# A change to a kernel

A Trainium2 kernel in Tile for eight cores. Each change is traced through the code before it is run; then its result is given, and at the end why.

## The inputs

From the reference program:

~~~python
kernel_name = 'mk_flamingo_gated_d1_seqx_r4_ab5aec'
~~~

The reference program's inputs, by name, type and shape, before any split over the cores:

~~~text
x: bfloat16 [4, 512, 512]
ctx_2048: bfloat16 [4, 1024, 512]
g_xattn: bfloat16 [1]
g_ffn: bfloat16 [1]
L0_xattn_wq: bfloat16 [512, 512]
L0_xattn_bq: bfloat16 [512]
L0_xattn_wkv: bfloat16 [1024, 512]
L0_xattn_bkv: bfloat16 [1024]
L0_xattn_wp: bfloat16 [512, 512]
L0_xattn_bp: bfloat16 [512]
L0_ffn_gate_w: bfloat16 [512, 1536]
L0_ffn_up_w: bfloat16 [512, 1536]
L0_ffn_down_w: bfloat16 [1536, 512]
L0_ffn_gate_scale: bfloat16 [1536]
L0_ffn_up_scale: bfloat16 [1536]
L0_ffn_down_scale: bfloat16 [512]
~~~

## The kernel

This version passes the check below. Lines that stand in the diff are not repeated here, as marked.

~~~python
from contextlib import ExitStack
import concourse.bass as bass
from concourse import mybir
from concourse.libnrt import PhysicalAddress, get_dma_mask_from_physical
from concourse.masks import make_identity
from concourse.replica_groups import logical_to_physical_core_id
FP = mybir.dt.float32
BF = mybir.dt.bfloat16
U16 = mybir.dt.uint16
I32 = mybir.dt.int32
ACT = mybir.ActivationFunctionType
ALU = mybir.AluOpType
AX = mybir.AxisListType
PSUM = bass.MemoryType.PSUM
SUM_LO, SUM_HI = 1e-20, 1e25
MAGIC = 12582912.0
SCALE = 1.0 / (32.0 ** 0.5)
ALL8 = ("core_a", "core_b", "hbm")
BATCH = ("core_a", "core_b")
def input_shard_spec():
    return {
        "x": (BATCH, "hbm", None),
        "ctx_2048": (BATCH, "hbm", None),
        "L0_xattn_wq": ("hbm", None),
        "L0_xattn_bq": ("hbm",),
        "L0_xattn_wp": (ALL8, None),
        "L0_ffn_gate_w": (BATCH, "hbm"),
        "L0_ffn_up_w": (BATCH, "hbm"),
        "L0_ffn_down_w": (None, ALL8),
        "L0_ffn_gate_scale": ("hbm",),
        "L0_ffn_up_scale": ("hbm",),
        "L0_ffn_down_scale": (ALL8,),
    }
def _phys(arm, r):
    return logical_to_physical_core_id(arm.logical - arm.logical % 8 + r, arm.node_id_4)
def _target(arm, r):
    ph = _phys(arm, r)
    pa = PhysicalAddress.from_phys(ph, node_id=arm.node_id_4)
    return dict(
        pid=pa.pnc,
        routing_id=pa.rid,
        dma_engine_mask=get_dma_mask_from_physical(arm.pa.phys, ph),
    )
def _count(arm, src, dst):
    return bin(get_dma_mask_from_physical(_phys(arm, src), _phys(arm, dst))).count("1")
def kernel(tc, ins, outs):
    nc = tc.nc
    out = outs[0]
    V, S, G, T = nc.vector, nc.scalar, nc.gpsimd, nc.tensor
    POOL = mybir.EngineType.Pool
    with ExitStack() as st:
        sb = st.enter_context(tc.tile_pool(name="sb", bufs=1))
        wk = st.enter_context(tc.tile_pool(name="wk", bufs=2))
        pp = st.enter_context(tc.tile_pool(name="pp", bufs=4))
        ps = st.enter_context(tc.tile_pool(name="ps", bufs=1, space=PSUM))
        def s_tile():
            return ps.tile([128, 2, 512], FP, tag="s", bufs=2, name="s")
        def b_tile(dt=FP):
            return ps.tile([128, 512] if dt == FP else [128, 1024], dt, tag="b", bufs=3, name="b")
        ctx_sb = sb.tile([128, 4, 512], BF, name="ctx_sb")
        cv = ins["ctx_2048"].rearrange("a (t p) c -> p (a t) c", p=128)
# ... lines 62 to 103 stand in the diff
        ident = sb.tile([128, 128], BF, name="ident")
# ... lines 105 to 127 stand in the diff
        land2 = [sb.tile([128, 8, 512], BF, name=f"land2{t}") for t in range(2)]
        bad1 = sb.tile([1, 16], FP, name="bad1")
# ... lines 130 to 140 stand in the diff
                cc.remote_dma(dst[:], src[:], remote_sem=sem, **_target(arm, me ^ 1))
                cc.wait_inc(sem, _count(arm, me ^ 1, me), acquire=[dst[:]])
        def transpose4(dst, src_blocks, copier):
            n = src_blocks[0].shape[0]
            p = b_tile(BF)
            for k in range(4):
                T.transpose(p[:, k * n:(k + 1) * n], src_blocks[k], ident[:n, :n])
            copier(dst, p[:, 0:4 * n].rearrange("p (k n) -> p k n", k=4))
        def vcopy(o, i):
            V.tensor_copy(o, i)
        def acopy(o, i):
            S.activation(o, i, ACT.Copy)
        def ctx_tile(t):
            transpose4(ctxS[:, :, t * 128:(t + 1) * 128], [ctx_sb[:, t, k * 128:(k + 1) * 128] for k in range(4)], acopy)
        def ln_stats(src, tag):
            stt = wk.tile([128, 6], FP, name=f"st{tag}", tag="bnst")
            V.bn_stats(stt[:], src)
            mv = sb.tile([128, 2], FP, name=f"mv{tag}")
            V.bn_aggr(mv[:], stt[:])
            ve = sb.tile([128, 1], FP, name=f"ve{tag}")
            V.tensor_scalar(ve[:], mv[:, 1:2], 1e-5, None, op0=ALU.add)
# ... lines 162 to 184 stand in the diff
            iv = sb.tile([128, 1], FP, name=f"iv{t}")
            V.reciprocal(iv[:], sx[:])
# ... lines 187 to 210 stand in the diff
        G.memset(vS[:, :, :, 32:33], 1.0)
        def ctx_rhs(half, k):
            return (ctxS, ctxR)[half][:, k, :]
        def k_proj(j, half, act):
            p = b_tile()
            for k in range(4):
                T.matmul(p[:], wkvT[:, k, j * 128:(j + 1) * 128], ctx_rhs(half, k), start=(k == 0), stop=(k == 3))
            o = kT[j][:, half * 512:(half + 1) * 512]
            if act:
                S.activation(o, p[:], ACT.Identity, bias=bkf[:, j:j + 1])
            else:
                V.tensor_scalar(o, p[:], bkf[:, j:j + 1], None, op0=ALU.add)
        def q_proj(j, slot):
            src = (xT[0], xR[0], xR[1], xT[1])[slot]
            p = b_tile()
# ... lines 226 to 256 stand in the diff
            V.tensor_scalar(sw[:], am[:], 1.0 / 127.0, 1e-8, op0=ALU.mult, op1=ALU.max)
            iv = sb.tile([64, 1], FP, name="wpiv")
# ... lines 259 to 272 stand in the diff
            sl, hp, half = tiles[n]
            j, r0 = hp // 2, (hp % 2) * 64
            s = s_tile()
            for kk in range(4):
                for hh in range(2):
                    r = r0 + 32 * hh
                    T.matmul(s[:, hh, kk * 128:(kk + 1) * 128],
                             kT[j][r:r + 32, half * 512 + kk * 128: half * 512 + (kk + 1) * 128],
                             qT[j][r:r + 32, sl, :], start=True, stop=True, tile_position=(r, 0))
            s_of[n] = s
        def ex(n):
# ... lines 284 to 294 stand in the diff
                    T.matmul(op[:, hd, :], p[:, hh, kk * 128:(kk + 1) * 128], vS[:, half * 4 + kk, hd, :],
                             start=(n % 8 == 0 and hh == 0 and kk == 0), stop=(half == 1 and kk == 3), skip_group_check=True)
        sums = sb.tile([128, 4, 8], FP, name="sums")
        def check_sums():
            ok = sb.tile([128, 32], FP, name="ok")
            fl = sums[:].rearrange("p s h -> p (s h)")
            V.tensor_scalar(ok[:], fl, SUM_LO, None, op0=ALU.is_ge)
            V.scalar_tensor_tensor(ok[:], fl, SUM_HI, ok[:], op0=ALU.is_le, op1=ALU.mult)
            okm = sb.tile([128, 1], FP, name="okm")
# ... lines 304 to 313 stand in the diff
            tot = sb.tile([1, 1], FP, name="tot")
            V.tensor_reduce(tot[:], bad8[:], axis=AX.XY, op=ALU.add)
# ... lines 316 to 332 stand in the diff
                    G.tensor_copy(wpr[:, 2 * i + e, :].rearrange("p (r o) -> p r o", r=8), src[:, :, bass.ds(off, 64)])
        def block(t, own, other, dst, tail, v=""):
            am2 = sb.tile([128, 2], FP, name=f"oam2{v or t}")
            V.tensor_reduce(am2[:, 1:2], other[:], axis=AX.X, op=ALU.max, apply_absolute_value=True)
            V.tensor_reduce(am2[:, 0:1], own[:], axis=AX.X, op=ALU.max, apply_absolute_value=True)
            so = sb.tile([128, 1], FP, name=f"so{v or t}")
            V.tensor_tensor(so[:], am2[:, 0:1], am2[:, 1:2], op=ALU.max)
            V.tensor_scalar(so[:], so[:], 1.0 / 127.0, 1e-8, op0=ALU.mult, op1=ALU.max)
            iv = sb.tile([128, 1], FP, name=f"oiv{v or t}")
            V.reciprocal(iv[:], so[:])
            oq = wk.tile([128, 512], BF, name="oq", tag="xd")
# ... lines 344 to 370 stand in the diff
                tt = wk.tile([128, 512], FP, name="tt", tag="qb")
                V.scalar_tensor_tensor(tt[:], th[:], 1.0, gp, op0=ALU.add, op1=ALU.mult)
                V.tensor_tensor(fu[:, g * 4:(g + 1) * 4, :].rearrange("p c n -> p (c n)"), up, tt[:], op=ALU.mult)
            for g in range(3):
                if tail:
                    s = s_tile()
                    pw = (s[:, 0, :], s[:, 1, :])
                else:
                    pw = (b_tile()[:], b_tile()[:])
                for w, base in ((0, 0), (1, 768)):
                    for c4 in range(4):
# ... lines 382 to 496 stand in the diff
                for half in range(2):
                    T.matmul(s[:, half, :], qT[j][r:r + 32, sl, :], kT[j][r:r + 32, half * 512:(half + 1) * 512],
                             start=True, stop=True, tile_position=(r, 0))
                mx = wk.tile([128, 1], FP, name="mx", tag="mx")
                V.tensor_reduce(mx[:], s[:], axis=AX.XY, op=ALU.max)
                V.tensor_scalar(mx[:], mx[:], -SCALE, None, op0=ALU.mult)
                p = pp.tile([128, 2, 512], BF, name="p", tag="p")
                S.activation(p[:], s[:], ACT.Exp, bias=mx[:], scale=SCALE)
                tp = b_tile(BF)
                for kc in range(8):
                    T.transpose(tp[:, kc * 128:(kc + 1) * 128], p[:, kc // 4, (kc % 4) * 128:(kc % 4 + 1) * 128], ident[:])
                pT = pp.tile([128, 8, 128], BF, name="pT", tag="p")
                V.tensor_copy(pT[:].rearrange("p k q -> p (k q)"), tp[:])
                for kc in range(8):
                    T.matmul(op[:, hd, :], pT[:, kc, :], vS[:, kc, hd, :], start=(kc == 0 and hd == 0), stop=(kc == 7),
# ... lines 512 to 519 stand in the diff
            pair_send(oR2[0], oS2[0], s_p0)
            exact(2, oS2[1][:])
            pair_send(oR2[1], oS2[1], s_p1)
            exact(0, own0[:])
            exact(3, own1[:])
# ... lines 525 to 529 stand in the diff
~~~

## The check

Each version is built for the chip and then run in the instruction-level simulator with its race detector on. The run must end, and the outputs must be finite and agree with the reference within bounds. A version can fail by a data race, a semaphore race, a deadlock, NaN or inf, wrong values, a read of memory that it has not written, or a refusal by the build. The simulator fills memory that was never written with NaN and refuses most reads of bytes that still belong to an earlier tile. Tile gives a tile its slot at its first write; tiles of one tag take their slots in the order in which the code first writes them, while other ready work may be reordered; a deadlock over slots is found when the kernel is built. The race detector takes semaphore waits and drains, with what follows from them, as order. Queue order serves between TensorE's matmuls and transposes, except in the row-tile case below; on another engine it does not order a compute instruction's write after an earlier compute instruction's read, whatever the distance. It also counts as data races, when nothing orders them, two engines on one PSUM bank and 32-partition quadrant, reads included; two matmuls from different row tiles of one tiling mode into one bank and quadrant; and two Pool instructions in which different Q7 cores both read or both write the same 16 partitions, the cores being counted from each operand's start partition. A wait on an engine's compute instruction covers its earlier compute instructions. Most reads of SBUF or PSUM bytes last written under another tensor's name are refused, padding included.

## Change 1, to the kernel above

~~~diff
--- before.py
+++ after.py
@@ -62,42 +62,46 @@
         x_sb = sb.tile([128, 2, 512], BF, name="x_sb")
         xv = ins["x"].rearrange("a (t p) c -> p (a t) c", p=128)
         wq_sb = sb.tile([128, 2, 512], BF, name="wq_sb")
-        wkv_sb = sb.tile([128, 4, 512], BF, name="wkv_sb")
+        wkv_sb = sb.tile([128, 4, 512], BF, name="wkv_sb", tag="wkv_sb")
         S.dma_start(out=ctx_sb[:, 0:2], in_=cv[:, 0:2])
         nc.sync.dma_start(out=x_sb[:, 0], in_=xv[:, 0])
-        nc.sync.dma_start(out=wq_sb[:], in_=ins["L0_xattn_wq"].rearrange("(t p) c -> p t c", p=128))
+        wqv = ins["L0_xattn_wq"].rearrange("(t p) c -> p t c", p=128)
+        nc.sync.dma_start(out=wq_sb[:, 0], in_=wqv[:, 0])
         S.dma_start(out=ctx_sb[:, 2:4], in_=cv[:, 2:4])
         spid = nc.sync.partition_id()
         h256 = (spid % 2) * 256
         wkv = ins["L0_xattn_wkv"]
-        nc.sync.dma_start(out=wkv_sb[:, 0:2], in_=wkv[bass.ds(h256, 256), :].rearrange("(t p) c -> p t c", p=128))
-        nc.sync.dma_start(out=x_sb[:, 1], in_=xv[:, 1])
-        nc.sync.dma_start(out=wkv_sb[:, 2:4], in_=wkv[bass.ds(h256 + 512, 256), :].rearrange("(t p) c -> p t c", p=128))
+        bkv = ins["L0_xattn_bkv"]
         bk_sb = sb.tile([128, 2], BF, name="bk_sb")
-        bkv = ins["L0_xattn_bkv"]
         bq_sb = sb.tile([128, 2], BF, name="bq_sb")
         bv_b = sb.tile([128, 256], BF, name="bv_b")
         bp_b = sb.tile([128, 512], BF, name="bp_b")
         g_b = sb.tile([128, 2], BF, name="g_b")
+        wp_sb = sb.tile([64, 512], BF, name="wp_sb")
+        gud = sb.tile([128, 2304], BF, name="gud")
+        sc_b = sb.tile([128, 1600], BF, name="sc_b")
+        nc.sync.dma_start(out=wkv_sb[:, 0:2], in_=wkv[bass.ds(h256, 256), :].rearrange("(t p) c -> p t c", p=128))
+        nc.sync.dma_start(out=bk_sb[:], in_=bkv[bass.ds(h256, 256)].rearrange("(t p) -> p t", p=128))
         nc.sync.dma_start(out=bq_sb[:], in_=ins["L0_xattn_bq"].rearrange("(t p) -> p t", p=128))
-        nc.sync.dma_start(out=bk_sb[:], in_=bkv[bass.ds(h256, 256)].rearrange("(t p) -> p t", p=128))
-        nc.sync.dma_start(out=bv_b[:], in_=bkv[bass.ds(h256 + 512, 256)].partition_broadcast(128))
-        wp_sb = sb.tile([64, 512], BF, name="wp_sb")
-        nc.sync.dma_start(out=wp_sb[:], in_=ins["L0_xattn_wp"][:, :])
-        gud = sb.tile([128, 2304], BF, name="gud")
+        nc.sync.dma_start(out=wq_sb[:, 1], in_=wqv[:, 1])
+        nc.sync.dma_start(out=wkv_sb[:, 2:4], in_=wkv[bass.ds(h256 + 512, 256), :].rearrange("(t p) c -> p t c", p=128))
+        nc.sync.dma_start(out=x_sb[:, 1], in_=xv[:, 1])
         nc.sync.dma_start(out=gud[:, 0:768], in_=ins["L0_ffn_gate_w"][:, :])
         nc.sync.dma_start(out=gud[:, 768:1536], in_=ins["L0_ffn_up_w"][:, :])
+        nc.sync.dma_start(out=sc_b[:, 0:768], in_=ins["L0_ffn_gate_scale"][:].partition_broadcast(128))
+        nc.sync.dma_start(out=sc_b[:, 768:1536], in_=ins["L0_ffn_up_scale"][:].partition_broadcast(128))
+        nc.sync.dma_start(out=wp_sb[:], in_=ins["L0_xattn_wp"][:, :])
         nc.sync.dma_start(out=gud[:, 1536:2304].rearrange("p (c o) -> p c o", c=12),
                           in_=ins["L0_ffn_down_w"].rearrange("(c p) o -> p c o", p=128))
-        sc_b = sb.tile([128, 1600], BF, name="sc_b")
-        nc.sync.dma_start(out=sc_b[:, 0:768], in_=ins["L0_ffn_gate_scale"][:].partition_broadcast(128))
-        nc.sync.dma_start(out=sc_b[:, 768:1536], in_=ins["L0_ffn_up_scale"][:].partition_broadcast(128))
         nc.sync.dma_start(out=sc_b[:, 1536:1600], in_=ins["L0_ffn_down_scale"][:].partition_broadcast(128))
+        nc.sync.dma_start(out=g_b[:, 1:2], in_=ins["g_ffn"][:].partition_broadcast(128))
+        nc.sync.dma_start(out=g_b[:, 0:1], in_=ins["g_xattn"][:].partition_broadcast(128))
+        nc.sync.dma_start(out=bv_b[:], in_=bkv[bass.ds(h256 + 512, 256)].partition_broadcast(128))
         nc.sync.dma_start(out=bp_b[:], in_=ins["L0_xattn_bp"][:].partition_broadcast(128))
-        nc.sync.dma_start(out=g_b[:, 0:1], in_=ins["g_xattn"][:].partition_broadcast(128))
-        nc.sync.dma_start(out=g_b[:, 1:2], in_=ins["g_ffn"][:].partition_broadcast(128))
-        ms = tc.manual_schedule(engines={mybir.EngineType.PE, mybir.EngineType.Activation})
+        ms = tc.manual_schedule(engines={mybir.EngineType.PE, mybir.EngineType.Activation, mybir.EngineType.DVE})
         ms.__enter__()
+        junk = sb.tile([128, 512], BF, name="junk")
+        V.memset(junk[:], 1.0)
         warm = sb.tile([128, 1], FP, name="warm")
         V.memset(warm[:], 0.0)
         S.activation(warm[:], warm[:], ACT.Tanh)
@@ -105,23 +109,28 @@
         make_identity(nc, ident[:])
         ones = sb.tile([128, 1], BF, name="ones")
         V.memset(ones[:], 1.0)
+        magic = sb.tile([128, 1], FP, name="magic")
+        V.memset(magic[:], MAGIC)
         mhalf = sb.tile([128, 1], FP, name="mhalf")
         V.memset(mhalf[:], -0.5)
         tg = sb.tile([128, 2], FP, name="tg")
         bkf = sb.tile([128, 2], FP, name="bkf")
         bqf = sb.tile([128, 2], FP, name="bqf")
-        G.tensor_copy(bkf[:], bk_sb[:])
-        G.tensor_copy(bqf[:], bq_sb[:])
         ctxS = sb.tile([128, 4, 512], BF, name="ctxS")
         ctxR = sb.tile([128, 4, 512], BF, name="ctxR")
         xT = [sb.tile([128, 4, 128], BF, name=f"xT{t}") for t in range(2)]
         xR = [sb.tile([128, 4, 128], BF, name=f"xR{t}") for t in range(2)]
-        pay = sb.tile([128, 2560], BF, name="pay")
-        allw = sb.tile([128, 8, 2560], BF, name="allw")
+        payp = sb.tile([128, 4, 64], BF, name="payp")
+        payg = sb.tile([128, 1536], BF, name="payg")
+        payd = sb.tile([128, 12, 64], BF, name="payd")
+        allp = sb.tile([128, 8, 256], BF, name="allp")
+        allg = sb.tile([128, 8, 1536], BF, name="allg")
+        alld = sb.tile([128, 8, 768], BF, name="alld")
         oS = [sb.tile([128, 256], BF, name=f"oS{t}") for t in range(2)]
         oR = [sb.tile([128, 256], BF, name=f"oR{t}") for t in range(2)]
         fin = [sb.tile([128, 512], BF, name=f"fin{t}") for t in range(2)]
-        land = [sb.tile([128, 8, 512], BF, name=f"land{t}") for t in range(2)]
+        land0 = sb.tile([128, 8, 512], BF, name="land0")
+        land1 = [sb.tile([128, 8, 256], BF, name=f"land1{t}") for t in range(2)]
         oS2 = [sb.tile([128, 256], BF, name=f"oS2{t}") for t in range(2)]
         oR2 = [sb.tile([128, 256], BF, name=f"oR2{t}") for t in range(2)]
         fin2 = [sb.tile([128, 512], BF, name=f"fin2{t}") for t in range(2)]
@@ -130,11 +139,12 @@
         bad8 = sb.tile([1, 8, 16], FP, name="bad8")
         cc = st.enter_context(tc.collective(
             replica_groups=[list(range(8))],
-            shared_outs=[ctxR[:], xR[0][:], xR[1][:], allw[:], oR[0][:], oR[1][:], land[0][:], land[1][:],
+            shared_outs=[ctxR[:], xR[0][:], xR[1][:], allp[:], allg[:], alld[:], oR[0][:], oR[1][:],
+                         land0[:], land1[0][:], land1[1][:],
                          bad8[:], oR2[0][:], oR2[1][:], land2[0][:], land2[1][:]],
-            sems=13,
+            sems=16,
         ))
-        s_c, s_x0, s_x1, s_w, s_o0, s_o1, s_f0, s_f1, s_bad, s_p0, s_p1, s_g0, s_g1 = cc.sems
+        s_c, s_x0, s_x1, s_wp, s_wg, s_wd, s_o0, s_o1, s_f0, s_f1, s_f2, s_bad, s_p0, s_p1, s_g0, s_g1 = cc.sems
         def pair_send(dst, src, sem):
             for arm in tc.SwitchCoreId([POOL]):
                 me = arm.logical % 8
@@ -162,23 +172,30 @@
             rstd = sb.tile([128, 1], FP, name=f"rstd{tag}")
             G.tensor_tensor(rstd[:], ve[:], mhalf[:], op=ALU.pow)
             return mv[:, 0:1], rstd
-        def quant(dst, src, scl, sx):
+        def quant(dst, src, scl, sx, first=None, rest=None):
+            rest = rest or V
+            n, w = src.shape[0], src.shape[1]
             a = wk.tile([128, 512], FP, name="qa", tag="qa")
-            n = src.shape[0]
-            w = src.shape[1]
-            V.tensor_scalar(a[:n, :w], src, scl, 127.0, op0=ALU.mult, op1=ALU.min)
+            if first is S:
+                S.activation(a[:n, :w], src, ACT.Identity, bias=magic[:n], scale=scl)
+            else:
+                V.tensor_scalar(a[:n, :w], src, scl, MAGIC, op0=ALU.mult, op1=ALU.add)
             b = wk.tile([128, 512], FP, name="qb", tag="qb")
-            V.tensor_scalar(b[:n, :w], a[:n, :w], -127.0, MAGIC, op0=ALU.max, op1=ALU.add)
+            rest.tensor_scalar(b[:n, :w], a[:n, :w], MAGIC + 127.0, MAGIC - 127.0, op0=ALU.min, op1=ALU.max)
             if sx is None:
-                V.tensor_scalar(dst, b[:n, :w], MAGIC, None, op0=ALU.subtract)
+                rest.tensor_scalar(dst, b[:n, :w], MAGIC, None, op0=ALU.subtract)
             else:
-                V.tensor_scalar(dst, b[:n, :w], MAGIC, sx, op0=ALU.subtract, op1=ALU.mult)
-        def x_tile(t):
+                rest.tensor_scalar(dst, b[:n, :w], MAGIC, sx, op0=ALU.subtract, op1=ALU.mult)
+        xst = {}
+        def x_stats(t):
             mean, rstd = ln_stats(x_sb[:, t], f"x{t}")
             xc = wk.tile([128, 512], FP, name="xc", tag="xc")
             V.tensor_scalar(xc[:], x_sb[:, t], mean, None, op0=ALU.subtract)
             am = sb.tile([128, 1], FP, name=f"am{t}")
             V.tensor_reduce(am[:], xc[:], axis=AX.X, op=ALU.max, apply_absolute_value=True)
+            xst[t] = rstd, xc, am
+        def x_quant(t):
+            rstd, xc, am = xst[t]
             sx = sb.tile([128, 1], FP, name=f"sx{t}")
             V.tensor_scalar(sx[:], am[:], rstd[:], 1.0 / 127.0, op0=ALU.mult, op1=ALU.mult)
             V.tensor_scalar(sx[:], sx[:], 1e-8, None, op0=ALU.max)
@@ -187,24 +204,30 @@
             V.tensor_scalar(iv[:], iv[:], rstd[:], None, op0=ALU.mult)
             xd = wk.tile([128, 512], BF, name="xd", tag="xd")
             quant(xd[:], xc[:], iv[:], sx[:])
-            transpose4(xT[t][:], [xd[:, k * 128:(k + 1) * 128] for k in range(4)], vcopy)
+            xst[t] = xd
+        def x_out(t):
+            transpose4(xT[t][:], [xst[t][:, k * 128:(k + 1) * 128] for k in range(4)], vcopy)
             pair_send(xR[t], xT[t], (s_x0, s_x1)[t])
         wqT = sb.tile([128, 4, 256], BF, name="wqT")
-        wqs = []
-        def wq_tile(j):
+        wqs, wqi, wqd = [], [], []
+        def wq_stats(j):
             am = sb.tile([128, 1], FP, name=f"wam{j}")
             V.tensor_reduce(am[:], wq_sb[:, j], axis=AX.X, op=ALU.max, apply_absolute_value=True)
             sw = sb.tile([128, 1], FP, name=f"wqs{j}")
             V.tensor_scalar(sw[:], am[:], 1.0 / 127.0, 1e-8, op0=ALU.mult, op1=ALU.max)
             iv = sb.tile([128, 1], FP, name=f"wiv{j}")
             V.reciprocal(iv[:], sw[:])
-            wd = wk.tile([128, 512], BF, name="wd", tag="xd")
-            quant(wd[:], wq_sb[:, j], iv[:], None)
-            transpose4(wqT[:, :, j * 128:(j + 1) * 128], [wd[:, k * 128:(k + 1) * 128] for k in range(4)], vcopy)
             wqs.append(sw)
+            wqi.append(iv)
+        def wq_quant(j, rest):
+            wd = sb.tile([128, 512], BF, name=f"wd{j}")
+            quant(wd[:], wq_sb[:, j], wqi[j][:], None, S, rest)
+            wqd.append(wd)
+        def wq_out(j):
+            transpose4(wqT[:, :, j * 128:(j + 1) * 128], [wqd[j][:, k * 128:(k + 1) * 128] for k in range(4)], vcopy)
         wkvT = sb.tile([128, 4, 512], BF, name="wkvT")
-        def wkv_tile(t):
-            transpose4(wkvT[:, :, t * 128:(t + 1) * 128], [wkv_sb[:, t, k * 128:(k + 1) * 128] for k in range(4)], acopy)
+        def wkv_tile(t, copier):
+            transpose4(wkvT[:, :, t * 128:(t + 1) * 128], [wkv_sb[:, t, k * 128:(k + 1) * 128] for k in range(4)], copier)
         kT = [sb.tile([128, 1024], BF, name=f"kT{j}") for j in range(2)]
         qT = [sb.tile([128, 4, 128], BF, name=f"qT{j}") for j in range(2)]
         vS = sb.tile([128, 8, 8, 33], BF, name="vS")
@@ -226,31 +249,50 @@
             for k in range(4):
                 T.matmul(p[:, 0:128], wqT[:, k, j * 128:(j + 1) * 128], src[:, k, :], start=(k == 0), stop=(k == 3))
             V.tensor_scalar(qT[j][:, slot, :], p[:, 0:128], wqs[j][:], bqf[:, j:j + 1], op0=ALU.mult, op1=ALU.add)
-        def v_proj(kc):
-            half, kk = kc // 4, kc % 4
+        def v_proj(kp, act):
             p = b_tile()
-            for k in range(4):
-                T.matmul(p[:, 0:256], ctx_rhs(half, k)[:, kk * 128:(kk + 1) * 128], wkvT[:, k, 256:512], start=(k == 0), stop=(k == 3))
-            V.tensor_tensor(vS[:, kc, :, 0:32], p[:, 0:256].rearrange("p (h d) -> p h d", h=8),
-                            bv_b[:].rearrange("p (h d) -> p h d", h=8), op=ALU.add)
-        def prep_weights():
+            for i in range(2):
+                half, kk = kp // 2, (kp % 2) * 2 + i
+                for k in range(4):
+                    T.matmul(p[:, i * 256:(i + 1) * 256], ctx_rhs(half, k)[:, kk * 128:(kk + 1) * 128], wkvT[:, k, 256:512],
+                             start=(k == 0), stop=(k == 3))
+            o = vS[:, 2 * kp:2 * kp + 2, :, 0:32]
+            i = p[:].rearrange("p (c h d) -> p c h d", c=2, h=8)
+            if act:
+                S.activation(o, i, ACT.Copy)
+            else:
+                V.tensor_copy(o, i)
+        def prep_exp():
             eb = sb.tile([128, 2304], U16, name="eb")
-            V.tensor_scalar(eb[:], gud[:].bitcast(U16), 0x7F80, None, op0=ALU.bitwise_and)
             em = eb[:].bitcast(BF)
-            V.tensor_scalar(em, em, 2.0 ** -6, 1.5 * 2.0 ** 20, op0=ALU.max, op1=ALU.mult)
-            for lo, hi in ((0, 768), (768, 1536), (1536, 2304)):
-                E = V if lo == 0 else G
-                t1 = wk.tile([128, 768], FP, name="t1", tag="t1")
-                E.tensor_tensor(t1[:], gud[:, lo:hi], em[:, lo:hi], op=ALU.add)
-                t2 = wk.tile([128, 768], FP, name="t2", tag="t2")
-                E.tensor_tensor(t2[:], t1[:], em[:, lo:hi], op=ALU.subtract)
-                if lo < 1536:
-                    E.tensor_tensor(pay[:, lo:hi], t2[:], sc_b[:, lo:hi], op=ALU.mult)
-                else:
-                    ds2 = sb.tile([128, 64], FP, name="ds2")
-                    V.tensor_scalar(ds2[:], sc_b[:, 1536:1600], tg[:, 1:2], 0.5, op0=ALU.mult, op1=ALU.mult)
-                    G.tensor_tensor(pay[:, lo:hi].rearrange("p (k i) -> p k i", k=12), t2[:].rearrange("p (k i) -> p k i", k=12),
-                                    ds2[:].unsqueeze(1).broadcast_to([128, 12, 64]), op=ALU.mult)
+            for lo, hi in ((0, 1536), (1536, 2304)):
+                V.tensor_scalar(eb[:, lo:hi], gud[:, lo:hi].bitcast(U16), 0x7F80, None, op0=ALU.bitwise_and)
+                V.tensor_scalar(em[:, lo:hi], em[:, lo:hi], 2.0 ** -6, 1.5 * 2.0 ** 20, op0=ALU.max, op1=ALU.mult)
+                yield
+            xst["em"] = em
+        def round_e4m3(E, lo, hi):
+            em = xst["em"]
+            t1 = wk.tile([128, 768], FP, name="t1", tag="t1")
+            E.tensor_tensor(t1[:], gud[:, lo:hi], em[:, lo:hi], op=ALU.add)
+            t2 = wk.tile([128, 768], FP, name="t2", tag="t2")
+            E.tensor_tensor(t2[:], t1[:], em[:, lo:hi], op=ALU.subtract)
+            return t2
+        def bcast(dst, src, sem):
+            inc = cc.remote_dma_broadcast_einops(dst[:], src, remote_sem=sem, repeat="R p f -> S p R f")
+            cc.wait_inc(sem, inc, acquire=[dst[:]])
+        def prep_gate_up():
+            for E, lo in ((V, 0), (G, 768)):
+                t2 = round_e4m3(E, lo, lo + 768)
+                E.tensor_tensor(payg[:, lo:lo + 768], t2[:], sc_b[:, lo:lo + 768], op=ALU.mult)
+            bcast(allg, payg[:], s_wg)
+        def prep_down():
+            t2 = round_e4m3(G, 1536, 2304)
+            ds2 = sb.tile([128, 64], FP, name="ds2")
+            V.tensor_scalar(ds2[:], sc_b[:, 1536:1600], tg[:, 1:2], 0.5, op0=ALU.mult, op1=ALU.mult)
+            G.tensor_tensor(payd[:], t2[:].rearrange("p (k i) -> p k i", k=12),
+                            ds2[:].unsqueeze(1).broadcast_to([128, 12, 64]), op=ALU.mult)
+            bcast(alld, payd[:].rearrange("p k i -> p (k i)"), s_wd)
+        def prep_wp():
             am = sb.tile([64, 1], FP, name="wpam")
             V.tensor_reduce(am[:], wp_sb[:], axis=AX.X, op=ALU.max, apply_absolute_value=True)
             sw = sb.tile([64, 1], FP, name="wps")
@@ -259,14 +301,15 @@
             V.reciprocal(iv[:], sw[:])
             wd = wk.tile([128, 512], BF, name="wd", tag="xd")
             quant(wd[:64], wp_sb[:], iv[:], sw[:])
-            transpose4(pay[:, 2304:2560].rearrange("p (k n) -> p k n", k=4), [wd[:64, k * 128:(k + 1) * 128] for k in range(4)], vcopy)
-            inc = cc.remote_dma_broadcast_einops(allw[:], pay[:], remote_sem=s_w, repeat="R p f -> S p R f")
-            cc.wait_inc(s_w, inc, acquire=[allw[:]])
+            yield 0
+            transpose4(payp[:], [wd[:64, k * 128:(k + 1) * 128] for k in range(4)], vcopy)
+            bcast(allp, payp[:].rearrange("p k n -> p (k n)"), s_wp)
+            yield 256
         def gate_w(k, c, base):
             o = base + (c % 6) * 128
-            return allw[:, 2 * k + c // 6, o:o + 128]
-        def down_w(c):
-            return allw[:, :, 1536 + c * 64: 1536 + (c + 1) * 64]
+            return allg[:, 2 * k + c // 6, o:o + 128]
+        def down_w(c, r0, r1):
+            return alld[:, r0:r1, c * 64:(c + 1) * 64]
         tiles = [(sl, hp, half) for sl in range(4) for half in range(2) for hp in range(4)]
         s_of, p_of, o_of = {}, {}, {}
         def qk(n):
@@ -284,11 +327,24 @@
             p = pp.tile([128, 2, 512], BF, name="p", tag="p")
             S.activation(p[:], s_of.pop(n)[:], ACT.Exp, scale=SCALE)
             p_of[n] = p
+        def o_tile():
+            return ps.tile([128, 512], FP, tag="o", bufs=1, name="o")
+        def o_view(t):
+            return t[:, 0:264].rearrange("p (h d) -> p h d", h=8)
+        def dummy(t, cols, start=False):
+            while cols > 0:
+                T.matmul(t[:, 384:512], junk[:, 0:128], junk[:, 128:256], start=start, stop=True, skip_group_check=True)
+                cols -= 128
+        def scale_rows(dst, op, rc):
+            t = wk.tile([128, 256], FP, name="on", tag="on")
+            V.tensor_tensor(t[:].rearrange("p (h d) -> p h d", h=8), op[:, :, 0:32],
+                            rc[:].unsqueeze(2).broadcast_to([128, 8, 32]), op=ALU.mult)
+            V.tensor_tensor(dst, t[:], bv_b[:], op=ALU.add)
         def pv(n):
             sl, hp, half = tiles[n]
             if n % 8 == 0:
-                o_of[sl] = ps.tile([128, 8, 33], FP, tag="o", bufs=1, name="o")
-            op, p = o_of[sl], p_of.pop(n)
+                o_of[sl] = o_tile()
+            op, p = o_view(o_of[sl]), p_of.pop(n)
             for hh in range(2):
                 for kk in range(4):
                     hd = hp * 2 + hh
@@ -304,10 +360,10 @@
             V.tensor_reduce(okm[:], ok[:], axis=AX.X, op=ALU.min)
             bad = sb.tile([128, 1], BF, name="bad")
             V.tensor_scalar(bad[:], okm[:], -1.0, 1.0, op0=ALU.mult, op1=ALU.add)
-            pc = ps.tile([128, 8, 33], FP, tag="o", bufs=1, name="o")
-            T.matmul(pc[0:1, 0, 0:1], bad[:], ones[:], start=True, stop=True)
+            pc = o_tile()
+            T.matmul(pc[0:1, 0:1], bad[:], ones[:], start=True, stop=True)
             V.memset(bad1[:], 0.0)
-            V.tensor_copy(bad1[:, 0:1], pc[0:1, 0, 0:1])
+            V.tensor_copy(bad1[:, 0:1], pc[0:1, 0:1])
             inc = cc.remote_dma_broadcast_einops(bad8[:], bad1[:], remote_sem=s_bad, repeat="R p f -> S p R f")
             cc.wait_inc(s_bad, inc, acquire=[bad8[:]])
             nbad = sb.tile([1, 1], I32, name="nbad")
@@ -316,17 +372,17 @@
             V.tensor_copy(nbad[:], tot[:])
             return nbad
         def norm(sl, dst):
-            op = o_of[sl]
+            op = o_view(o_of[sl])
             V.tensor_copy(sums[:, sl, :], op[:, :, 32])
             rc = wk.tile([128, 8], FP, name="rc", tag="rc")
-            V.reciprocal(rc[:], op[:, :, 32])
-            V.tensor_tensor(dst.rearrange("p (h d) -> p h d", h=8), op[:, :, 0:32],
-                            rc[:].unsqueeze(2).broadcast_to([128, 8, 32]), op=ALU.mult)
-        wpr = sb.tile([128, 4, 512], BF, name="wpr")
+            V.reciprocal(rc[:], sums[:, sl, :])
+            scale_rows(dst, op, rc)
+        wr = {}
         def wp_rel():
             gp = G.partition_id()
+            wpr = wr[0] = sb.tile([128, 4, 512], BF, name="wpr", tag="wkv_sb")
             hh = (gp % 2) * 128
-            src = allw[:, :, 2304:2560]
+            src = allp
             for i in range(2):
                 for e in range(2):
                     off = (hh + e * 64) if i == 0 else (128 - hh + e * 64)
@@ -344,27 +400,30 @@
             quant(oq[:, 0:256], own[:], iv[:], None)
             quant(oq[:, 256:512], other[:], iv[:], None)
             V.tensor_scalar(so[:], so[:], tg[:, 0:1], None, op0=ALU.mult)
-            yield
-            oT = sb.tile([128, 4, 128], BF, name=f"oT{v or t}")
+            for _ in range(3):
+                yield 0
+            oT = sb.tile([128, 4, 128], BF, name=f"oT{v or t}", tag=f"oT{0 if v else t}")
             transpose4(oT[:], [oq[:, k * 128:(k + 1) * 128] for k in range(4)], vcopy)
-            yield
-            yield
+            yield 512
+            yield 0
             p = b_tile()
             for k in range(4):
-                T.matmul(p[:], oT[:, k, :], wpr[:, k, :], start=(k == 0), stop=(k == 3))
-            x1 = sb.tile([128, 512], FP, name=f"x1{v or t}")
+                T.matmul(p[:], oT[:, k, :], wr[0][:, k, :], start=(k == 0), stop=(k == 3))
+                if k == 1:
+                    yield 1024
+            x1 = sb.tile([128, 512], FP, name=f"x1{v or t}", tag=f"x1{0 if v else t}")
             V.scalar_tensor_tensor(x1[:], p[:], so[:], xb[t][:], op0=ALU.mult, op1=ALU.add)
             mean, rstd = ln_stats(x1[:], f"f{v or t}")
             xn = wk.tile([128, 512], BF, name="xn", tag="xd")
             V.tensor_scalar(xn[:], x1[:], mean, rstd[:], op0=ALU.subtract, op1=ALU.mult)
-            yield
-            yield
-            yield
-            xnT = sb.tile([128, 4, 128], BF, name=f"xnT{v or t}")
+            yield 1024
+            for _ in range(3):
+                yield 0
+            xnT = sb.tile([128, 4, 128], BF, name=f"xnT{v or t}", tag=f"xnT{0 if v else t}")
             transpose4(xnT[:], [xn[:, k * 128:(k + 1) * 128] for k in range(4)], vcopy)
-            yield
-            fu = sb.tile([128, 12, 128], BF, name=f"fu{v or t}")
-            pend = []
+            yield 512
+            yield 0
+            fu = sb.tile([128, 12, 128], BF, name=f"fu{v or t}", tag=f"fu{0 if v else t}")
             def act(g, gp, up):
                 th = wk.tile([128, 512], FP, name="th", tag="qa")
                 S.activation(th[:], gp, ACT.Tanh, scale=0.5)
@@ -382,115 +441,167 @@
                         for k in range(4):
                             T.matmul(pw[w][:, c4 * 128:(c4 + 1) * 128], gate_w(k, g * 4 + c4, base), xnT[:, k, :],
                                      start=(k == 0), stop=(k == 3))
-                        yield
-                act(g, *pw)
+                        if w and c4 == 3:
+                            act(g, *pw)
+                        yield 512
             p = b_tile()
-            for c in range(12):
-                T.matmul(p[:], fu[:, c, :], down_w(c), start=(c == 0), stop=(c == 11))
-                if c % 2:
-                    yield
-            V.tensor_tensor(dst[:], p[:], x1[:], op=ALU.add)
-        def final_send(land, fin, t, sem):
+            nh = 2 if tail else 1
+            for h in range(nh):
+                cols = slice(h * 512 // nh, (h + 1) * 512 // nh)
+                for c in range(12):
+                    T.matmul(p[:, cols], fu[:, c, :], down_w(c, h * 8 // nh, (h + 1) * 8 // nh), start=(c == 0), stop=(c == 11))
+                    if c < 11:
+                        yield 512 // nh
+                V.tensor_tensor(dst[:, cols], p[:, cols], x1[:, cols], op=ALU.add)
+                yield 1
+        def final_send(land, src, sem):
             for arm in tc.SwitchCoreId([POOL]):
                 me = arm.logical % 8
-                cc.remote_dma(land[t][:, me, :], fin[t][:], remote_sem=sem, **_target(arm, 0))
+                cc.remote_dma(land[:, me, :], src, remote_sem=sem, **_target(arm, 0))
                 if me == 0:
-                    cc.wait_inc(sem, sum(_count(arm, r, 0) for r in range(8)), acquire=[land[t][:]])
-        def store(land, t):
+                    cc.wait_inc(sem, sum(_count(arm, r, 0) for r in range(8)), acquire=[land[:]])
+        def store(land, t, cols):
             with tc.If(spid == 0):
                 for hb in range(2):
-                    nc.sync.dma_start(out=out.rearrange("b (h q p) c -> q h p b c", h=2, q=2)[t, hb],
-                                      in_=land[t][:].rearrange("p (b h) c -> h p b c", h=2)[hb])
+                    nc.sync.dma_start(out=out.rearrange("b (h q p) c -> q h p b c", h=2, q=2)[t, hb][:, :, cols],
+                                      in_=land[:].rearrange("p (b h) c -> h p b c", h=2)[hb])
         own0 = sb.tile([128, 256], BF, name="own0")
         own1 = sb.tile([128, 256], BF, name="own1")
         xb = []
+        def run(gens, budget):
+            done = 0
+            while gens and done < budget:
+                c = next(gens[0], None)
+                if c is None:
+                    gens.pop(0)
+                elif c == 0:
+                    break
+                else:
+                    done += c
+            return done
+        wt = o_tile()
+        dummy(wt, 1920, True)
         ctx_tile(0)
         ctx_tile(1)
-        x_tile(0)
+        x_stats(0)
+        wq_stats(0)
         ctx_tile(2)
         ctx_tile(3)
         pair_send(ctxR, ctxS, s_c)
-        wq_tile(0)
-        wkv_tile(0)
-        wkv_tile(1)
-        wq_tile(1)
+        wq_quant(0, G)
+        wkv_tile(0, acopy)
+        x_quant(0)
+        V.tensor_copy(bkf[:], bk_sb[:])
+        V.tensor_copy(bqf[:], bq_sb[:])
+        dummy(wt, 512, True)
         k_proj(0, 0, True)
+        wkv_tile(1, acopy)
+        k_proj(1, 0, True)
+        wq_out(0)
+        x_out(0)
+        dummy(wt, 256, True)
         q_proj(0, 0)
-        k_proj(1, 0, True)
-        q_proj(1, 0)
+        wq_stats(1)
+        wq_quant(1, V)
         qk(0)
         qk(1)
-        wkv_tile(2)
-        wkv_tile(3)
-        x_tile(1)
-        for kc in range(4):
-            v_proj(kc)
-        def startup_rest():
-            k_proj(0, 1, False)
-            yield
-            k_proj(1, 1, False)
-            yield
-            v_proj(4)
-            v_proj(5)
-            yield
-            v_proj(6)
-            v_proj(7)
-            yield
-            for slot in (1, 2, 3):
-                for j in range(2):
-                    q_proj(j, slot)
-                    yield
+        wkv_tile(2, vcopy)
+        wkv_tile(3, vcopy)
+        wq_out(1)
+        q_proj(1, 0)
         def late_consts():
             S.activation(tg[:], g_b[:], ACT.Tanh)
             for t in range(2):
                 b = sb.tile([128, 512], FP, name=f"xb{t}")
                 V.scalar_tensor_tensor(b[:], bp_b[:], tg[:, 0:1], x_sb[:, t], op0=ALU.mult, op1=ALU.add)
                 xb.append(b)
-        def pull(gen, k=1):
-            for _ in range(k):
-                if next(gen, "end") == "end":
-                    return False
-            return True
-        rest = startup_rest()
-        blk = None
-        for n in range(32):
-            ex(n)
+        def rest():
+            yield from prep_wp()
+            late_consts()
+            prep_down()
+            x_stats(1)
+            yield 0
+            x_quant(1)
+            yield 0
+            yield 0
+            yield 0
+            x_out(1)
+            yield 512
+            for slot in (3, 2):
+                for j in range(2):
+                    q_proj(j, slot)
+                    yield 512
+        def first(n):
             if n == 0:
-                late_consts()
-                prep_weights()
+                v_proj(0, False)
+            elif n == 1:
+                k_proj(0, 1, True)
+                v_proj(1, False)
+            elif n == 2:
+                k_proj(1, 1, True)
+                for _ in prep_exp():
+                    pass
+            elif n == 3:
+                v_proj(2, False)
+            elif n == 4:
+                v_proj(3, False)
+            elif n == 5:
+                q_proj(0, 1)
+                q_proj(1, 1)
+                prep_gate_up()
+        gens = [rest()]
+        for n in range(34):
+            if n < 32:
+                ex(n)
             if n + 2 < 32:
                 qk(n + 2)
-            pv(n)
-            if n == 7:
-                norm(0, own0[:])
-            if n == 15:
-                norm(1, oS[0][:])
-                pair_send(oR[0], oS[0], s_o0)
-                wp_rel()
-            if n == 23:
-                norm(2, oS[1][:])
-                pair_send(oR[1], oS[1], s_o1)
-            if n == 18:
-                blk = block(0, own0, oR[0], fin[0], False)
-            if blk is None:
-                pull(rest)
-            else:
-                pull(blk, 2)
+            m = n - 2
+            if n < 6:
+                first(n)
+            if m >= 0:
+                pv(m)
+                if m == 7:
+                    norm(0, own0[:])
+                if m == 15:
+                    norm(1, oS[0][:])
+                    pair_send(oR[0], oS[0], s_o0)
+                    wp_rel()
+                if m == 18:
+                    gens.append(block(0, own0, oR[0], fin[0], False))
+                if m == 23:
+                    norm(2, oS[1][:])
+                    pair_send(oR[1], oS[1], s_o1)
+                done = run(gens, 1024) if n > 5 else 1024
+                if done < 512 and m % 8 != 7:
+                    dummy(o_of[tiles[m][0]], 512 - done)
         norm(3, own1[:])
-        while pull(blk):
-            pass
-        final_send(land, fin, 0, s_f0)
-        blk = block(1, own1, oR[1], fin[1], True)
-        pull(blk, 5)
-        nbad = check_sums()
-        while pull(blk):
-            pass
-        store(land, 0)
-        final_send(land, fin, 1, s_f1)
-        store(land, 1)
+        wt = o_tile()
+        last = [block(1, own1, oR[1], fin[1], True)]
+        step = 0
+        while last:
+            c = next(last[0], None)
+            if c is None:
+                break
+            if c == 0:
+                if gens:
+                    run(gens, 2048)
+                else:
+                    dummy(wt, 768, True)
+            if not gens and not step:
+                step = 1
+                final_send(land0, fin[0][:], s_f0)
+                nbad = check_sums()
+                wt = o_tile()
+            if c == 1 and step == 1:
+                step = 2
+                final_send(land1[0], fin[1][:, 0:256], s_f1)
+        store(land0, 0, slice(0, 512))
+        final_send(land1[1], fin[1][:, 256:512], s_f2)
+        store(land1[0], 1, slice(0, 256))
+        store(land1[1], 1, slice(256, 512))
         ms.__exit__(None, None, None)
         def exact(sl, dst):
-            op = ps.tile([128, 8, 33], FP, tag="o", bufs=1, name="o")
+            op = o_view(o_tile())
             for hd in range(8):
                 j, r = hd // 4, (hd % 4) * 32
                 s = s_tile()
@@ -512,8 +623,7 @@
                              skip_group_check=True)
             rc = wk.tile([128, 8], FP, name="rc", tag="rc")
             V.reciprocal(rc[:], op[:, :, 32])
-            V.tensor_tensor(dst.rearrange("p (h d) -> p h d", h=8), op[:, :, 0:32],
-                            rc[:].unsqueeze(2).broadcast_to([128, 8, 32]), op=ALU.mult)
+            scale_rows(dst, op, rc)
         flag = nc.values_load(nbad[0:1, 0:1], min_val=0, max_val=1024)
         with tc.If(flag > 0):
             exact(1, oS2[0][:])
@@ -525,5 +635,5 @@
             for t, own, sem in ((0, own0, s_g0), (1, own1, s_g1)):
                 for _ in block(t, own, oR2[t], fin2[t], True, "x"):
                     pass
-                final_send(land2, fin2, t, sem)
-                store(land2, t)
+                final_send(land2[t], fin2[t][:], sem)
+                store(land2[t], t, slice(0, 512))
~~~

### Trace

1. Hunks in order.
 - Loads: reordered; `wq_sb` split into two DMAs; `wkv_sb` gets a tag; DVE joins `manual_schedule`; `junk` is new.
 - Tiles: `magic` new; `bkf`/`bqf` copies leave Pool; `pay`/`allw` become `payp/payg/payd` and `allp/allg/alld`; `land` becomes `land0`, `land1[0..1]`; `sems=16`.
 - `quant`, `x_tile`, `wq_tile` are split; `v_proj` handles two chunks per bank; bias `bv_b` moves to `scale_rows`.
 - Weight preparation becomes `prep_*` with three broadcasts.
 - `o` tiles become whole [128,512] banks; `dummy` matmuls use columns 384:512; `wpr` shares `wkv_sb`'s slot.
 - `block` yields costs, shares tags with its "x" copies and halves the tail's down projection.
 - The main loop runs `pv` two tiles late; the tail interleaves two blocks.

2. Semaphores. The unpacking names s_c, s_x0, s_x1, s_wp, s_wg, s_wd, s_o0, s_o1, s_f0, s_f1, s_f2, s_bad, s_p0, s_p1, s_g0, s_g1: 16, equal to `sems=16`. Each serves one transfer, `s_f1` for `land1[0]` and `s_f2` for `land1[1]`, so no wait can be met by another transfer's increments.

3. Space. The payloads sum to 512+3072+1536 = 5120 bytes, as `pay` did; the gathered ones to 4096+24576+12288 = 40960, as `allw` did; the landing tiles stay at 16384. `wpr`'s 4096 bytes and the "x" copies fall away; `junk`, `wd0`, `wd1` and `on` add about 5 KiB. SBUF does not grow. PSUM: 2×2 + 3 + 1 = 8 banks.

4. Quantisation. `mult` by scl then `add` MAGIC rounds to an integer; the clamp at MAGIC±127 uses exactly representable floats; MAGIC is then subtracted. This equals clamping before rounding. On ScalarE, `bias=magic[:n], scale=scl` are per-partition pointers, which the Trainium skill's ScalarE page allows. `magic` is memset before. `wq_quant(0, G)` has SBUF operands only, legal for Pool. Closed.

5. Startup order. `wq_stats(0)` appends `wqs` and `wqi` before `wq_quant(0, G)`; `wq_out(0)` and `x_out(0)` precede `q_proj(0, 0)`; `wkv_tile(0)` precedes `k_proj(0, 0)`, `wkv_tile(1)` precedes `k_proj(1, 0)`. `bkf`, `bqf` are written by DVE before either. `qk(0)`, `qk(1)` use j=0, slot 0: present. `qk(2)` at n=0 needs `qT[1]` slot 0 and `kT[1]`: `q_proj(1, 0)` stands before the loop.

6. Main loop, first trips.
 - n=0: `v_proj(0)`. n=1: `k_proj(0,1)`, `v_proj(1)`.
 - n=2: `qk(4)` (half 1, j=0) reads the half written at n=1; `pv(0)` reads chunks 0..3, written at n=0,1.
 - n=4: `qk(6)` needs `kT[1]` half 1, written at n=2.
 - n=5: `q_proj(.,1)`; n=6: `qk(8)` is the first slot-1 read, and `pv(4)` reads chunks 4..7 from n=3,4.

7. Does `rest` deliver slot 2 in time? `run` starts at n=6, m=4. Zero yields stop m=4 through m=8 (at m=5 after 256, `prep_down` and `x_stats(1)`). m=9: `x_out(1)` and `q_proj(0,3)`. m=10: `q_proj(1,3)`, `q_proj(0,2)`. m=11 (n=13): `q_proj(1,2)`, then exhausted. `qk(16)` comes at n=14. In time. `prep_down` reads `tg` after `late_consts`, and `xst["em"]` after `prep_exp` is exhausted at n=2. `wp_rel` at m=15 follows the `allp` broadcast of m=5.

8. Do two `v_proj` groups harm each other in one bank? The second `start=True` clears bits over the bank, not data (the Trainium skill, PSUM), and the first group has ended by then. The evacuation follows both. Moving the bias is sound: the normalised weights sum to 1, so adding `bv_b` after division gives the same result; column 32 remains the sum.

9. Do the dummies corrupt `o`? They write 384:512, while `o_view` spans 0:264. In the loop they use start=False after pv's bank-wide start at m%8==0, so they clear no bit that pv needs. They first overwrite, then add 128 each, finite and unread. `m % 8 != 7` keeps them off a tile after `norm`. PE writes against DVE reads in that bank are one tensor's bank overlap, which Tile serialises. Closed.

10. Live slots: at ex(n), p holds n, n-1, n-2 plus none older: 3 of 4. s holds n+1 and n+2: 2 of 2, with `ex(n)` freeing the slot before `qk(n+2)`.

11. Block 0. Appended at m=18: zeros at 18, 19, 20; 21: transposes; 22: two matmuls; 23: the rest and `x1`; 24..26 zeros; 27: transposes; 28..31: eight gate/up yields, g=0 complete. Its `b` tiles are two, held over several m; nothing else in the loop takes `b` then.

12. Tail. `last` yields three zeros: each `run(gens, 2048)` gives 4 yields, so g=1 finishes at zero 2 and g=2's first half at zero 3. Then block 1's transpose takes a `b`: live are pw[0], the transpose, then pw[1] at zero 4, three at most. PE, ACT and DVE follow program order, and with three live at most each slot waits only for earlier work. Zeros 5 and 6 do down c=0..7; zero 7 does c=8..10 (1536), then 1, then StopIteration pops it. `gens` is empty, so `step = 1`, `final_send(land0...)` and `check_sums()` run: `nbad` is defined. Zero 8 runs dummies in the new `wt`. The first `yield 1` then meets step==1 and sends `land1[0]`.

13. The `wt` made after `norm(3, ...)` is never written, because gens is non-empty at zeros 1..6 and zero 7 replaces it. Could it hold the `o` slot against `pc`? A slot is given at first write, so it takes none. Closed on that rule.

14. The split down projection: h=0 ends, DVE reads `p[:, 0:256]`, and PE writes 256:512 of the same bank. It would collide if unordered; the two are one tile's bank, which Tile serialises between engines. `alld[:, 0:4, ...]` gives 4×64 = 256 columns, matching `p[:, cols]`. The send of `fin[1][:, 0:256]` is disjoint from the later write of 256:512.

15. Does DVE in program order, or Pool blocked by a wait, make a cross-core cycle? All cores share one program; each send stands before its matching wait in the same order, and a DVE read of `oR` or `bad8` depends only on earlier sends. No cycle.

16. Shared slots: `wpr` takes `wkv_sb`'s slot after the last `wkv_tile(3)` transpose; same shape and dtype, and nothing reads `wkv_sb` later. The "x" tiles reuse block 0's slots after its last read. `store` slices `cols` on the output and each landing tile's full width: 512, 256, 256, covering everything.

17. Weighing: no fault found. The riskiest new access is the DVE read of `p[:, 0:256]` beside PE writes to its bank, closed by Tile's bank-level ordering; the never-written `wt` is a smaller doubt. The forecast is a pass.

Verdict before the run: it passes the check (chance of passing: 77 in 100).

### Result

The version passed the check.

## Why change 1 passed

A near version read memory that it had not written, or went out of bounds:

~~~text
concourse.bass_interp.WorkerFailure: Worker process crashed during simulation: 1 (exit code 1), 3 (exit code 1), 5 (exit code 1), 6 (exit code 1), 7 (exit code 1)
Worker 1 raised RuntimeError: Attempt to read data for sbuf tensor kT0_198 (id: 60) accessed memory that's uninitialized
(The other workers' errors are in this exception's `raised`, and on stderr.)
~~~

From that version to this one:

~~~diff
--- before.py
+++ after.py
@@ -517,25 +517,4 @@
                 xb.append(b)
         def rest():
-            v_proj(0, False)
-            yield 1024
-            yield 0
-            v_proj(1, False)
-            yield 1024
-            k_proj(0, 1, True)
-            yield 2048
-            k_proj(1, 1, True)
-            yield 2048
-            v_proj(2, False)
-            yield 2048
-            v_proj(3, False)
-            yield 2048
-            for _ in prep_exp():
-                pass
-            prep_gate_up()
-            yield 0
-            q_proj(0, 1)
-            yield 512
-            q_proj(1, 1)
-            yield 512
             yield from prep_wp()
             late_consts()
@@ -553,4 +532,22 @@
                     q_proj(j, slot)
                     yield 512
+        def first(n):
+            if n == 0:
+                v_proj(0, False)
+            elif n == 1:
+                k_proj(0, 1, True)
+                v_proj(1, False)
+            elif n == 2:
+                k_proj(1, 1, True)
+                for _ in prep_exp():
+                    pass
+            elif n == 3:
+                v_proj(2, False)
+            elif n == 4:
+                v_proj(3, False)
+            elif n == 5:
+                q_proj(0, 1)
+                q_proj(1, 1)
+                prep_gate_up()
         gens = [rest()]
         for n in range(34):
@@ -560,7 +557,6 @@
                 qk(n + 2)
             m = n - 2
-            if n == 0:
-                run(gens, 1024)
-                run(gens, 1024)
+            if n < 6:
+                first(n)
             if m >= 0:
                 pv(m)
@@ -576,5 +572,5 @@
                     norm(2, oS[1][:])
                     pair_send(oR[1], oS[1], s_o1)
-                done = run(gens, 1024)
+                done = run(gens, 1024) if n > 5 else 1024
                 if done < 512 and m % 8 != 7:
                     dummy(o_of[tiles[m][0]], 512 - done)
~~~

The place most easily broken is the second half of `kT`. Tile n=4 is slot 0, half 1, hp 0, so `qk(4)` reads `kT[0]` columns 512 to 1023, and `qk(6)` reads the same half of `kT[1]`. `qk(n + 2)` issues them at n=2 and n=4. In the passing version `first(n)` runs `k_proj(0, 1, True)` at n=1 and `k_proj(1, 1, True)` at n=2, so each write stands in the code before its reader.

The near version left these projections in `rest()`, metered by budget. At n=0, `run(gens, 1024)` twice gives `v_proj(0)` and then stops at `yield 0`. At n=1, m is -1 and nothing runs. At n=2 `qk(4)` is issued before `run`, which stands after `pv(m)`. So `kT[0]`'s second half has no writer yet. The message names exactly that tensor: "sbuf tensor kT0_198 ... uninitialized".

The deciding rule comes from code and message: Tile tracks dependencies through accesses already traced, so a read written ahead of its producer waits for nothing, and the simulator refuses the unwritten bytes. `v_proj(2)` and `v_proj(3)` at n=3 and n=4 likewise precede `pv(4)` at n=6.

On a chip. No chip run of this version is shown, and a pass in the simulator leaves that open.

The trace in hindsight. The forecast was right. Step 6 decided it, placing `k_proj` at n=1 and n=2 before `qk(4)` and `qk(6)`; step 7 did the same for slot 2.
The counts of step 11 hold on a recount: three zeros end m=24, 25 and 26, the transposes come at m=27, and m=28 to 31 issue two gate/up groups each, eight in all. The three live `p` tiles of step 10 hold too.
The build settles the never-written `wt` of step 13, and the pass settles in the simulator the shared bank of step 14.

To carry over. When work is metered by a budgeted generator beside a software-pipelined loop, list for each prefetched read such as `qk(n + 2)` the trip at which its producer is issued, and check that it stands earlier in the code.
